# A change to a kernel

A Trainium2 kernel in raw Bass. Each change is traced through the code before it is run; then its result is given, and at the end why.

## The inputs

From the reference program:

~~~python
kernel_name = 'mk_conv_preact_d1_conv_nchw32_8ffce0'
~~~

The reference program's inputs, by name, type and shape:

~~~text
x: float32 [4, 32, 384, 196]
L0_conv_fc1_w: float32 [1536, 384]
L0_conv_fc1_b: float32 [1536]
L0_conv_fc1_gamma: float32 [1536]
L0_conv_fc1_beta: float32 [1536]
L0_conv_fc2_w: float32 [384, 1536]
L0_conv_fc2_b: float32 [384]
L0_conv_fc2_gamma: float32 [384]
L0_conv_fc2_beta: float32 [384]
~~~

## The kernel

This version passes the check below.

~~~python
from contextlib import ExitStack
import concourse.bass as bass
from concourse import mybir
F32 = mybir.dt.float32
F16 = mybir.dt.float16
F8 = mybir.dt.float8e4
I32 = mybir.dt.int32
ALU = mybir.AluOpType
ACT = mybir.ActivationFunctionType
AX = mybir.AxisListType
T, B, C, H, N = 4, 32, 384, 1536, 196
P = 128
PAIR = 2
G = B // PAIR
PN = PAIR * N
TN = T * PN
KC = C // P
HC = H // P
HP = HC // 2
TAU = 1.5
EPS = 1e-5
KEEP = 1.0 - 1.0 / TAU
XRING = 4
SPIKE_RING = 3
STAGES = 4
UNITS = 6
W_PARTS = {(2, t): (0, t) for t in range(4)}
W_PARTS.update({(5, t): (1, t) for t in range(KC)})
W1_PART = HC // 4
RESIDS = 3
LAST = G - 3
EARLY = LAST - 4
def pair_of(s):
    return (s + G - XRING) % G
ENDS = G - LAST
JOBS = [(s, m) for s in range(LAST) for m in range(HC)]
JOBS += [(s, m) for s in range(LAST, G) for m in range(4)]
JOBS += [(s, m) for m in range(4, HC) for s in range(LAST, G)]
END_JOBS = ENDS * HC
FIRST = 4
PIECES = T * FIRST
JOB = {sm: j for j, sm in enumerate(JOBS)}
FINAL = [max(i for i in range(END_JOBS) if JOBS[LAST * HC + i][1] // 2 == q) for q in range(HP)]
UNIT_LOADS = {7: 0, 9: 1, 13: 2, 16: 3, 19: 4, 22: 5, 25: 6, 28: 7, 31: 8, 34: 9}
def spiking_mlp(nc, x, fc1_w, fc1_b, fc1_gamma, fc1_beta, fc2_w, fc2_b, fc2_gamma, fc2_beta, out):
    with ExitStack() as ctx:
        def sb(name, shape, dt):
            return ctx.enter_context(nc.sbuf_tensor(name, shape, dt))
        def sem(name):
            return ctx.enter_context(nc.semaphore(name))
        ctx.enter_context(nc.allow_non_contiguous_dma(reason="per-channel parameters, a few KB"))
        w2_hi = sb("w2_hi", [P, HC, C], F16)
        w2_lo = sb("w2_lo", [P, HC, C], F16)
        ident = sb("ident", [P, P], F32)
        ones = sb("ones", [P, P], F32)
        eps = sb("eps", [P, 2], F32)
        affine1 = sb("affine1", [P, G, 2 * T * KC], F32)
        par1 = sb("par1", [P, 3, HC], F32)
        par2 = sb("par2", [P, 3, KC], F32)
        scale1 = sb("scale1", [P, 2, HC], F32)
        fixed = sb("fixed", [P, 4, HC], F32)
        beta1 = sb("beta1", [P, KC], F32)[:, :]
        scale2 = sb("scale2", [P, 2, KC], F32)
        affine2 = sb("affine2", [P, 2, HC], F32)
        tiny = sb("tiny", [P, 12, HC], F32)
        h_moments = sb("h_moments", [P, HC, 2], F32)
        XT = T * KC * PN
        x_mem = sb("x_mem", [P, XRING * XT], F32)
        x_ring = x_mem[:, :].rearrange("p (r t b k n) -> p r t b k n", r=XRING, t=T, b=PAIR, k=KC)
        hid = x_mem[:, :].rearrange("p (u m n) -> p u m n", u=UNITS, m=2)
        SPIKES = KC * TN // 4
        WORDS = 2 * KC * H // 2 + HC * G * T * 6 + SPIKE_RING * SPIKES + STAGES * TN + KC * PN
        mem = sb("mem", [P, WORDS], F32)
        o = 0
        w1_hi = mem[:, o:o + KC * H // 2].bitcast(F16).rearrange("p (k h) -> p k h", k=KC)
        o += KC * H // 2
        w1_lo = mem[:, o:o + KC * H // 2].bitcast(F16).rearrange("p (k h) -> p k h", k=KC)
        o += KC * H // 2
        over_w1 = o
        h_stats = mem[:, o:o + HC * G * T * 6].rearrange("p (m s v) -> p m s v", m=HC, v=6)
        h_triplets = h_stats.rearrange("p m s (e v) -> p m (s e) v", v=3)
        o += HC * G * T * 6
        spikes1 = mem[:, o:o + SPIKE_RING * SPIKES].bitcast(F8).rearrange("p (r k n) -> p r k n", r=SPIKE_RING, k=KC)
        o += SPIKE_RING * SPIKES
        stage = mem[:, o:o + STAGES * TN].rearrange("p (r n) -> p r n", r=STAGES)
        o += STAGES * TN
        lif1_state = mem[:, o:o + KC * PN]
        SP2 = HC * TN // 4
        spikes2_mem = sb("spikes2_mem", [P, SP2], F32)
        spikes2 = [v.bitcast(F8).rearrange("p (m n) -> p m n", m=HC) for v in (spikes2_mem[:, :], mem[:, 0:SP2])]
        lif2_state = sb("lif2_state", [P, 2, 2 * PN], F32)
        resid = mem[:, SP2:SP2 + RESIDS * KC * TN].rearrange("p (r u k n) -> p r u k n", r=RESIDS, u=T * PAIR, k=KC)
        assert SP2 + RESIDS * KC * TN <= WORDS
        o = over_w1
        w1_nat = mem[:, o:o + HC * C].rearrange("p (m c) -> p m c", m=HC)
        o += HC * C
        w2_nat = mem[:, o:o + KC * H].rearrange("p (k h) -> p k h", k=KC)
        o += KC * H
        w_turned = mem[:, o:o + 4 * 512].rearrange("p (r n) -> p r n", r=4)
        assert o + 4 * 512 <= WORDS
        NS = G * T * KC
        stats = spikes2_mem[:, 0:6 * NS]
        mu, m2, tmp_a, tmp_b = (spikes2_mem[:, (6 + i) * NS:(7 + i) * NS] for i in range(4))
        gn_mean, gn_var, gn_rstd, gn_tmp, gn_shift = (
            spikes2_mem[:, 10 * NS + i * G * T:10 * NS + (i + 1) * G * T] for i in range(5))
        h_spill = nc.dram_tensor("h_spill", (G, HC, P, TN), F32, kind="Internal").ap()
        psum = ctx.enter_context(nc.psum_tensor("psum", [P, 8, 512], F32))
        halves = psum[:, :, :].rearrange("p (f t) n -> p f t n", f=2)[:, :, :, 0:PN]
        by_sample = psum[:, :, :].rearrange("p (f t) (b n) -> p f (t b) n", f=2, b=PAIR)[:, :, :, 0:N]
        GN_BANK = 6
        w_loaded = [[sem(f"w1_loaded{i}") for i in range(4)], [sem(f"w2_loaded{i}") for i in range(KC)]]
        w_peaks = sem("w_peaks")
        par1_loaded = sem("par1_loaded")
        par2_loaded = sem("par2_loaded")
        consts_set = sem("consts_set")
        w_scales = sem("w_scales")
        w_scaled = sem("w_scaled")
        w_transposed = sem("w_transposed")
        w_hi_set = sem("w_hi_set")
        w_lo_set = sem("w_lo_set")
        x_loaded = [[sem(f"x_loaded{r}_{t}") for t in range(T)] for r in range(XRING)]
        x_free = sem("x_free")
        dve_step = sem("dve_step")
        gn_sums = sem("gn_sums")
        bn_sums = sem("bn_sums")
        var_out = sem("var_out")
        root_in = sem("root_in")
        root_out = sem("root_out")
        affine1_ready = sem("affine1_ready")
        y_act = sem("y_act")
        lif1_step = sem("lif1_step")
        y_dve = sem("y_dve")
        first_spikes = sem("first_spikes")
        first_done = sem("first_done")
        first_read = sem("first_read")
        spikes1_ready = sem("spikes1_ready")
        g1_done = sem("g1_done")
        g1_read = sem("g1_read")
        h_counted = sem("h_counted")
        early_part = sem("early_part")
        h_stored = [sem(f"h_stored{r}") for r in range(STAGES)]
        affine2_ready = sem("affine2_ready")
        h_loaded = [sem(f"h_loaded{r}") for r in range(UNITS)]
        h_scaled = sem("h_scaled")
        lif2_step = [sem(f"lif2_step{c}") for c in range(2)]
        spikes2_ready = sem("spikes2_ready")
        g2_done = sem("g2_done")
        g2_read = sem("g2_read")
        final_done = sem("final_done")
        final_read = sem("final_read")
        resid_loaded = [sem(f"resid_loaded{r}") for r in range(RESIDS)]
        resid_added = [[sem(f"resid_added{r}_{t}") for t in range(T)] for r in range(RESIDS)]
        resid_biased = sem("resid_biased")
        stored = [sem(f"stored{r}") for r in range(RESIDS)]
        def w_part(n, i):
            if n == 0:
                rows = slice(i * W1_PART, (i + 1) * W1_PART)
                return w1_nat[:, rows, :], fc1_w.rearrange("(m p) c -> p m c", p=P)[:, rows, :], rows
            return w2_nat[:, i:i + 1, :], fc2_w.rearrange("(p k) h -> p k h", k=KC)[:, i:i + 1, :], slice(i, i + 1)
        def dram(a, t, g):
            return a[t, g * PAIR:(g + 1) * PAIR, :, :].rearrange("b (p k) n -> p b (k n)", k=KC)
        block = ctx.enter_context(nc.Block())
        @block.sync
        def _(sp):
            def load_piece(g, r, t):
                sp.dma_start(x_ring[:, r, t, :, :, :].rearrange("p b k n -> p b (k n)"), dram(x, t, g)
                             ).then_inc(x_loaded[r][t], 16)
            def load_tile(g, r):
                for t in range(T):
                    load_piece(g, r, t)
            for g in range(G):
                if g >= XRING:
                    sp.wait_ge(x_free, g - XRING + 1)
                for t in range(T):
                    load_piece(g, g % XRING, t)
                    if (g, t) in W_PARTS:
                        n, i = W_PARTS[g, t]
                        here, there, rows = w_part(n, i)
                        sp.dma_start(here, there).then_inc(w_loaded[n][i], 16)
            def reload(s):
                if s < G:
                    sp.wait_ge(spikes1_ready, s - XRING + 1)
                    load_tile(pair_of(s), s % XRING)
            def store_hidden(j):
                s, m = JOBS[j]
                if j < FIRST:
                    sp.wait_ge(first_read, PIECES - FIRST + j + 1)
                else:
                    sp.wait_ge(g1_read, j + 1 - FIRST)
                sp.dma_start(h_spill[s, m, :, :], stage[:, j % STAGES, :]).then_inc(h_stored[j % STAGES], 16)
            def load_hidden(u):
                n, q = u // HP, u % HP
                if n >= G:
                    return
                for s, m in ((n, 2 * q), (n, 2 * q + 1)):
                    j = JOB[s, m]
                    sp.wait_ge(h_stored[j % STAGES], 16 * (j // STAGES + 1))
                if u < UNITS:
                    sp.wait_ge(spikes1_ready, G)
                else:
                    sp.wait_ge(spikes2_ready, u - UNITS + 1)
                sp.dma_start(hid[:, u % UNITS, :, :], h_spill[n, 2 * q:2 * q + 2, :, :].rearrange("m p n -> p m n")
                             ).then_inc(h_loaded[u % UNITS], 16)
            def load_resid(n):
                sp.wait_ge(stored[n % RESIDS], 16 * T * (n // RESIDS))
                for t in range(T):
                    sp.dma_start(resid[:, n % RESIDS, t * PAIR:(t + 1) * PAIR, :, :].rearrange("p b k n -> p b (k n)"),
                                 dram(x, t, pair_of(n))).then_inc(resid_loaded[n % RESIDS], 16)
            def store_result(n, t):
                sp.dma_start(dram(out, t, pair_of(n)),
                             resid[:, n % RESIDS, t * PAIR:(t + 1) * PAIR, :, :].rearrange("p b k n -> p b (k n)")
                             ).then_inc(stored[n % RESIDS], 16)
            reload(XRING)
            for s in range(LAST):
                if s == 1:
                    for i, v in enumerate((fc1_b, fc1_gamma, fc1_beta)):
                        sp.dma_start(par1[:, i, :], v.rearrange("(m p) -> p m", p=P)).then_inc(par1_loaded, 16)
                for m in range(HC):
                    store_hidden(JOB[s, m])
                    if m == 8:
                        reload(s + 1 + XRING)
            for i in range(END_JOBS):
                store_hidden(LAST * HC + i)
                if i in UNIT_LOADS:
                    load_hidden(UNIT_LOADS[i])
            sp.wait_ge(affine2_ready, HP)
            for r in range(STAGES):
                sp.wait_ge(h_stored[r], 16 * len(JOBS) // STAGES)
            load_hidden(UNITS + 4)
            load_hidden(UNITS + 5)
            for n in range(1, G):
                load_hidden((n + 1) * HP)
                load_hidden((n + 1) * HP + 1)
                load_hidden((n + 1) * HP + 2)
                load_hidden((n + 1) * HP + 3)
                for t in range(T):
                    sp.wait_ge(resid_added[(n - 1) % RESIDS][t], 16 * ((n - 1) // RESIDS + 1))
                    store_result(n - 1, t)
                load_hidden((n + 1) * HP + 4)
                load_hidden((n + 1) * HP + 5)
                if n == G - 2:
                    load_resid(G - 1)
            for t in range(T):
                sp.wait_ge(final_read, t + 1)
                store_result(G - 1, t)
            for r in range(RESIDS):
                sp.wait_ge(stored[r], 16 * T * len(range(r, G, RESIDS)))
        @block.scalar
        def _(act):
            for i, v in enumerate((fc2_b, fc2_gamma, fc2_beta)):
                act.dma_start(par2[:, i, :], v.rearrange("(p k) -> p k", k=KC)).then_inc(par2_loaded, 16)
            act.wait_ge(w_scales, 1)
            for m in range(HC):
                act.activation(w1_nat[:, m, :], w1_nat[:, m, :], ACT.Copy, scale=scale1[:, 0, m:m + 1]
                               ).then_inc(w_scaled, 1)
            act.wait_ge(w_scales, 2)
            for k in range(KC):
                act.activation(w2_nat[:, k, :], w2_nat[:, k, :], ACT.Copy, scale=scale2[:, 0, k:k + 1]
                               ).then_inc(w_scaled, 1)
            for q in range(9 + HC):
                act.wait_ge(w_transposed, q + 1)
                if q >= 4:
                    act.wait_ge(w_lo_set, q - 3)
                if q < 9:
                    cols, high = 512, w1_hi[:, q // 3, (q % 3) * 512:(q % 3 + 1) * 512]
                else:
                    cols, high = C, w2_hi[:, q - 9, :]
                act.activation(w_turned[:, q % 4, 0:cols], psum[:, q % 4, 0:cols], ACT.Copy).then_inc(w_hi_set, 1)
                act.activation(high, psum[:, q % 4, 0:cols], ACT.Copy).then_inc(w_hi_set, 1)
            act.wait_ge(consts_set, 4)
            act.activation(eps[:, 1:2], eps[:, 0:1], ACT.Sqrt)
            act.wait_ge(gn_sums, 4)
            act.activation(gn_rstd, psum[:, GN_BANK + 1, 0:G * T], ACT.Sqrt, scale=0.25 / C, bias=eps[:, 0:1]
                           ).then_inc(root_out, 1)
            act.activation(gn_var, psum[:, GN_BANK + 1, 0:G * T], ACT.Identity, scale=0.25 / C, bias=eps[:, 0:1]
                           ).then_inc(var_out, 1)
            act.wait_ge(bn_sums, 1)
            act.activation(tiny[:, 3, 0:KC], tiny[:, 7, 0:KC], ACT.Sqrt, scale=0.25 / (G * T), bias=eps[:, 0:1]
                           ).then_inc(root_out, 1)
            def normalise(s, e):
                t, k = e // KC, e % KC
                r, g = s % XRING, pair_of(s)
                act.wait_ge(affine1_ready, 1 if s == 0 else 2 if s < XRING else 3)
                act.wait_ge(x_loaded[r][t], 16 * (G // XRING + s // XRING))
                act.activation(x_ring[:, r, t, :, k, :], x_ring[:, r, t, :, k, :], ACT.Identity,
                               scale=affine1[:, g, e:e + 1], bias=affine1[:, g, T * KC + e:T * KC + e + 1]
                               ).then_inc(y_act, 1)
            def keep_hidden(j):
                act.wait_ge(g1_done, j + 1 - FIRST)
                if j >= STAGES:
                    act.wait_ge(h_counted, j - STAGES + 1)
                    act.wait_ge(h_stored[j % STAGES], 16 * (j // STAGES))
                act.activation(stage[:, j % STAGES, :].rearrange("p (t n) -> p t n", t=T), halves[:, j % 2, :, :], ACT.Copy
                               ).then_inc(g1_read, 1)
            def scale_hidden(u, i):
                n, m = u // HP, 2 * (u % HP) + i
                act.wait_ge(affine2_ready, u + 1 if n == 0 else HP)
                act.wait_ge(h_loaded[u % UNITS], 16 * (u // UNITS + 1))
                act.activation(hid[:, u % UNITS, i, :], hid[:, u % UNITS, i, :], ACT.Identity,
                               scale=affine2[:, 0, m:m + 1], bias=affine2[:, 1, m:m + 1]).then_inc(h_scaled, 1)
            def keep_pieces(t):
                for m in range(FIRST):
                    i = t * FIRST + m
                    act.wait_ge(first_done, i + 1)
                    act.activation(stage[:, m, t * PN:(t + 1) * PN], halves[:, i // T % 2, i % T, :], ACT.Copy
                                   ).then_inc(first_read, 1)
            normalise(0, 0)
            for e in range(KC, 3 * KC):
                normalise(0, e)
            keep_pieces(0)
            for e in range(3 * KC, T * KC):
                normalise(0, e)
            keep_pieces(1)
            for e in range(T * KC // 2):
                normalise(1, e)
            keep_pieces(2)
            for e in range(T * KC // 2, T * KC):
                normalise(1, e)
            keep_pieces(3)
            for s in range(LAST):
                for m in range(HC):
                    if JOB[s, m] >= FIRST:
                        keep_hidden(JOB[s, m])
                    if s < LAST - 1:
                        normalise(s + 2, m)
                    elif m < HC // 2:
                        normalise(s + 2, 2 * m)
                        normalise(s + 2, 2 * m + 1)
            def affine2_root(q):
                at = slice(2 * q, 2 * q + 2)
                act.wait_ge(root_in, q + 1)
                act.activation(tiny[:, 3, at], tiny[:, 2, at], ACT.Sqrt).then_inc(root_out, 1)
            for i in range(END_JOBS):
                keep_hidden(LAST * HC + i)
                if i < T * KC // 2:
                    normalise(G - 1, 2 * i)
                    normalise(G - 1, 2 * i + 1)
                for q in range(HP):
                    if i == FINAL[q] + 2:
                        affine2_root(q)
                    if i == FINAL[q] + 3:
                        scale_hidden(q, 0)
                    if i == FINAL[q] + 4:
                        scale_hidden(q, 1)
            affine2_root(HP - 1)
            for i in range(2):
                scale_hidden(HP - 1, i)
            def result(n, k):
                e = n * KC + k
                act.wait_ge(g2_done, e + 1)
                if k == 0 and n >= RESIDS:
                    act.wait_ge(stored[n % RESIDS], 16 * T * (n // RESIDS))
                act.activation(resid[:, n % RESIDS, :, k, :], by_sample[:, e % 2, :, :], ACT.Identity,
                               scale=scale2[:, 1, k:k + 1], bias=par2[:, 0, k:k + 1]).then_inc(g2_read, 1)
            for r in range(STAGES):
                act.wait_ge(h_stored[r], 16 * len(JOBS) // STAGES)
            act.wait_ge(affine2_ready, HP)
            for n in range(G - 1):
                for k in range(KC):
                    for u in ((n + 1) * HP + 2 * k, (n + 1) * HP + 2 * k + 1):
                        for i in range(2):
                            scale_hidden(u, i)
                    if k > 0:
                        result(n, k - 1)
                result(n, KC - 1)
            act.wait_ge(resid_loaded[(G - 1) % RESIDS], 16 * T)
            for k in range(KC):
                v = resid[:, (G - 1) % RESIDS, :, k, :]
                act.activation(v, v, ACT.Identity, scale=1.0, bias=par2[:, 0, k:k + 1]).then_inc(resid_biased, 1)
        @block.vector
        def _(dve):
            count = [0]
            def link(ins):
                count[0] += 1
                ins.then_inc(dve_step, 1)
                dve.wait_ge(dve_step, count[0])
            def weight_peak(n, i):
                here, _, rows = w_part(n, i)
                dve.wait_ge(w_loaded[n][i], 16)
                dve.tensor_reduce(tiny[:, n, rows], here, AX.X, ALU.max, apply_absolute_value=True).then_inc(w_peaks, 1)
            def weight_scales(n, sc, rows):
                dve.wait_ge(w_peaks, 4 if n == 0 else 4 + KC)
                big = tiny[:, n, 0:rows]
                link(dve.tensor_scalar(big, big, 2.0 ** -100, None, ALU.max))
                expo = tiny[:, 2 + n, 0:rows].bitcast(I32)
                link(dve.tensor_scalar(expo, big.bitcast(I32), 0x7F800000, None, ALU.bitwise_and))
                link(dve.tensor_scalar(sc[:, 0, :].bitcast(I32), expo, -1.0, float(268 << 23), ALU.mult, ALU.add))
                link(dve.tensor_scalar(sc[:, 1, :].bitcast(I32), expo, float(-(14 << 23)), None, ALU.add))
                dve.sem_inc(w_scales, 1)
            for g in range(G):
                r = g % XRING
                for t in range(T):
                    dve.wait_ge(x_loaded[r][t], 16 * (g // XRING + 1))
                    for k in range(KC):
                        e = (g * T + t) * KC + k
                        ins = dve.bn_stats(stats[:, 6 * e:6 * e + 6], x_ring[:, r, t, :, k, :])
                    if t == T - 1:
                        ins.then_inc(x_free, 1)
                    if (g, t) in W_PARTS:
                        n, i = W_PARTS[g, t]
                        weight_peak(n, i)
                        if n == 0 and i == 3:
                            weight_scales(0, scale1, HC)
                        if n == 1 and i == KC - 1:
                            weight_scales(1, scale2, KC)
                            dve.wait_ge(par2_loaded, 48)
                            link(dve.tensor_scalar(beta1, par2[:, 2, :], 1.0 / TAU, None, ALU.mult))
            dve.wait_ge(x_free, G)
            def by_chunk(v):
                return v.rearrange("p (s k) -> p s k", k=KC)
            def by_tile(v):
                return v.rearrange("p (g t) -> p g t", g=G)
            def over_chunks(v):
                return v.unsqueeze(2).to_broadcast([P, G * T, KC])
            def over_slots(v):
                return v.unsqueeze(1).to_broadcast([P, G * T, KC])
            def newton_rsqrt(dst, var, tmp, n):
                dve.wait_ge(root_out, n)
                link(dve.reciprocal(dst, dst))
                link(dve.scalar_tensor_tensor(out=tmp, in0=dst, scalar=-0.5, in1=dst, op0=ALU.mult, op1=ALU.mult))
                dve.wait_ge(var_out, 1)
                link(dve.tensor_tensor(tmp, tmp, var, ALU.mult))
                link(dve.scalar_tensor_tensor(out=dst, in0=tmp, scalar=1.5, in1=dst, op0=ALU.add, op1=ALU.mult))
            st = stats.rearrange("p (s v) -> p v s", v=6)
            sums = psum[:, GN_BANK, 0:G * T]
            link(dve.tensor_tensor(mu, st[:, 1, :], st[:, 4, :], ALU.add))
            dve.sem_inc(gn_sums, 1)
            link(dve.tensor_tensor(tmp_a, st[:, 1, :], st[:, 4, :], ALU.subtract))
            link(dve.tensor_tensor(tmp_a, tmp_a, tmp_a, ALU.mult))
            link(dve.tensor_tensor(m2, st[:, 2, :], st[:, 5, :], ALU.add))
            link(dve.scalar_tensor_tensor(out=m2, in0=tmp_a, scalar=PN / 4.0, in1=m2, op0=ALU.mult, op1=ALU.add))
            dve.wait_ge(gn_sums, 2)
            link(dve.scalar_tensor_tensor(out=by_chunk(mu), in0=over_chunks(sums), scalar=-1.0 / C, in1=by_chunk(mu),
                                          op0=ALU.mult, op1=ALU.add))
            link(dve.tensor_tensor(tmp_a, mu, mu, ALU.mult))
            link(dve.scalar_tensor_tensor(out=tmp_a, in0=m2, scalar=4.0 / PN, in1=tmp_a, op0=ALU.mult, op1=ALU.add))
            dve.sem_inc(gn_sums, 1)
            link(dve.tensor_scalar(gn_mean, sums, 0.5 / C, None, ALU.mult))
            newton_rsqrt(gn_rstd, gn_var, gn_tmp, 1)
            bn_sum, bn_var, bn_rstd, bn_tmp, bn_scale, bn_square, bn_shift = (tiny[:, i, 0:KC] for i in (1, 2, 3, 4, 5, 7, 8))
            link(dve.tensor_tensor(by_chunk(mu), by_chunk(mu), over_chunks(gn_rstd), ALU.mult))
            link(dve.tensor_reduce(bn_sum, mu.rearrange("p (s k) -> p k s", k=KC), AX.X, ALU.add))
            link(dve.tensor_tensor(gn_tmp, gn_rstd, gn_rstd, ALU.mult))
            link(dve.scalar_tensor_tensor(out=by_chunk(tmp_a), in0=over_slots(bn_sum), scalar=-1.0 / (G * T),
                                          in1=by_chunk(mu), op0=ALU.mult, op1=ALU.add))
            link(dve.tensor_tensor(by_chunk(tmp_b), by_chunk(m2), over_chunks(gn_tmp), ALU.mult))
            link(dve.tensor_tensor(tmp_a, tmp_a, tmp_a, ALU.mult))
            link(dve.scalar_tensor_tensor(out=tmp_a, in0=tmp_b, scalar=4.0 / PN, in1=tmp_a, op0=ALU.mult, op1=ALU.add))
            link(dve.tensor_reduce(bn_square, tmp_a.rearrange("p (s k) -> p k s", k=KC), AX.X, ALU.add))
            dve.sem_inc(bn_sums, 1)
            link(dve.tensor_scalar(bn_var, bn_square, 0.25 / (G * T), EPS, ALU.mult, ALU.add))
            link(dve.scalar_tensor_tensor(out=gn_shift, in0=gn_mean, scalar=-1.0, in1=gn_rstd, op0=ALU.mult, op1=ALU.mult))
            newton_rsqrt(bn_rstd, bn_var, bn_tmp, 2)
            link(dve.scalar_tensor_tensor(out=bn_scale, in0=bn_rstd, scalar=1.0 / TAU, in1=par2[:, 1, :],
                                          op0=ALU.mult, op1=ALU.mult))
            link(dve.scalar_tensor_tensor(out=bn_shift, in0=bn_sum, scalar=-0.5 / (G * T), in1=bn_scale,
                                          op0=ALU.mult, op1=ALU.mult))
            link(dve.tensor_tensor(bn_shift, bn_shift, beta1, ALU.add))
            def set_affine1(g0, g1):
                shape = [P, g1 - g0, T, KC]
                scale, shift = (affine1[:, g0:g1, i * T * KC:(i + 1) * T * KC].rearrange("p g (t k) -> p g t k", k=KC)
                                for i in range(2))
                rstd, moved = (by_tile(v)[:, g0:g1, :].unsqueeze(3).to_broadcast(shape) for v in (gn_rstd, gn_shift))
                gain1, offset1 = (v.unsqueeze(1).unsqueeze(1).to_broadcast(shape) for v in (bn_scale, bn_shift))
                dve.tensor_tensor(scale, rstd, gain1, ALU.mult).then_inc(dve_step, 1)
                dve.tensor_tensor(shift, moved, gain1, ALU.mult).then_inc(dve_step, 1)
                count[0] += 2
                dve.wait_ge(dve_step, count[0])
                dve.tensor_tensor(shift, shift, offset1, ALU.add).then_inc(affine1_ready, 1)
            set_affine1(pair_of(0), pair_of(0) + 1)
            set_affine1(pair_of(1), G)
            set_affine1(0, pair_of(0))
            inv = scale1[:, 1, :]
            bias, gamma, beta = par1[:, 0, :], par1[:, 1, :], par1[:, 2, :]
            inv_squared, gain, inv_gain, offset = (fixed[:, i, :] for i in range(4))
            HALF = KC * N
            LIF1_OPS = 2 * PAIR * (T - 1)
            def lif1(s, i):
                r = s % XRING
                t, b = i // (2 * PAIR), i % PAIR
                here = x_ring[:, r, t, b, :, :].rearrange("p k n -> p (k n)")
                after = x_ring[:, r, t + 1, b, :, :].rearrange("p k n -> p (k n)")
                state = lif1_state[:, b * HALF:(b + 1) * HALF]
                if i >= 2:
                    dve.wait_ge(lif1_step, s * LIF1_OPS + i - 1)
                if i % (2 * PAIR) < PAIR:
                    if t == 0:
                        dve.wait_ge(y_act, (s * T + 1) * KC - (KC - 1))
                    ins = dve.scalar_tensor_tensor(out=state, in0=here, scalar=1.0, in1=here,
                                                   op0=ALU.is_lt, op1=ALU.mult)
                else:
                    dve.wait_ge(y_act, (s * T + t + 2) * KC - (KC - 1))
                    ins = dve.scalar_tensor_tensor(out=after, in0=state, scalar=KEEP, in1=after,
                                                   op0=ALU.mult, op1=ALU.add)
                ins.then_inc(lif1_step, 1)
            def fire1(s):
                if s >= SPIKE_RING:
                    dve.wait_ge(g1_done, (s - SPIKE_RING + 1) * HC - FIRST)
                dve.wait_ge(lif1_step, (s + 1) * LIF1_OPS)
                dve.tensor_scalar(spikes1[:, s % SPIKE_RING, :, :].rearrange("p k (u n) -> p u k n", n=N),
                                  x_ring[:, s % XRING, :, :, :, :].rearrange("p t b k n -> p (t b) k n"),
                                  1.0, None, ALU.is_ge, saturate=False).then_inc(spikes1_ready, 1)
            def count_hidden(j):
                s, m = JOBS[j]
                if j >= FIRST:
                    dve.wait_ge(g1_read, j + 1 - FIRST)
                for t in range(T):
                    if j < FIRST:
                        dve.wait_ge(first_read, t * FIRST + j + 1)
                    ins = dve.bn_stats(h_stats[:, m, s * T + t, :], stage[:, j % STAGES, t * PN:(t + 1) * PN])
                ins.then_inc(h_counted, 1)
            dve.wait_ge(w_lo_set, 9 + HC)
            g, r = pair_of(0), 0
            for k in range(1, KC):
                dve.wait_ge(x_loaded[r][0], 16 * (G // XRING))
                dve.tensor_scalar(x_ring[:, r, 0, :, k, :], x_ring[:, r, 0, :, k, :], affine1[:, g, k:k + 1],
                                  affine1[:, g, T * KC + k:T * KC + k + 1], ALU.mult, ALU.add).then_inc(y_dve, 1)
            dve.wait_ge(y_dve, KC - 1)
            for t in range(T):
                if t == 0:
                    dve.wait_ge(y_act, 1)
                else:
                    dve.wait_ge(lif1_step, 2 * PAIR * t)
                dve.tensor_scalar(spikes1[:, 0, :, :].rearrange("p k (u n) -> p u k n", n=N)[:, t * PAIR:(t + 1) * PAIR, :, :],
                                  x_ring[:, r, t, :, :, :], 1.0, None, ALU.is_ge, saturate=False
                                  ).then_inc(first_spikes if t < T - 1 else spikes1_ready, 1)
                if t < T - 1:
                    for i in range(2 * PAIR * t, 2 * PAIR * (t + 1)):
                        lif1(0, i)
            def gather_early(m):
                late = h_triplets[:, m, 8 * EARLY - 1, :]
                link(dve.bn_aggr(h_moments[:, m, :], h_triplets[:, m, 0:8 * EARLY, :].rearrange("p s v -> p (s v)")))
                dve.memset(late[:, 0:1], float(EARLY * TN)).then_inc(early_part, 1)
                dve.tensor_copy(late[:, 1:2], h_moments[:, m, 0:1]).then_inc(early_part, 1)
                dve.tensor_scalar(late[:, 2:3], h_moments[:, m, 1:2], float(EARLY * TN), None, ALU.mult
                                  ).then_inc(early_part, 1)
            for s in range(LAST - 1):
                if s == EARLY - 1:
                    dve.wait_ge(par1_loaded, 48)
                    link(dve.tensor_tensor(inv_squared, inv, inv, ALU.mult))
                    link(dve.tensor_scalar(gain, gamma, 1.0 / TAU, None, ALU.mult))
                    link(dve.tensor_tensor(inv_gain, gain, inv, ALU.mult))
                    link(dve.tensor_scalar(offset, beta, 1.0 / TAU, None, ALU.mult))
                for m in range(HC):
                    count_hidden(JOB[s, m])
                    if s >= EARLY and m % 3 == 2:
                        if s == EARLY and m == 2:
                            dve.wait_ge(h_counted, EARLY * HC)
                        gather_early((s - EARLY) * 4 + m // 3)
                    if m < LIF1_OPS // 2:
                        lif1(s + 1, 2 * m)
                        lif1(s + 1, 2 * m + 1)
                    elif m == LIF1_OPS // 2:
                        fire1(s + 1)
            for m in range(HC):
                count_hidden(JOB[LAST - 1, m])
                if m < 4:
                    for i in range(3 * m, 3 * m + 3):
                        lif1(LAST, i)
                elif m == 4:
                    fire1(LAST)
                elif m < 9:
                    for i in range(3 * (m - 5), 3 * (m - 5) + 3):
                        lif1(LAST + 1, i)
                elif m == 9:
                    fire1(LAST + 1)
            chain_ops = [0, 0]
            def lif2(u, c, i):
                t = i // 2
                v = hid[:, u % UNITS, :, :]
                here, after = v[:, :, t * PN:(t + 1) * PN], v[:, :, (t + 1) * PN:(t + 2) * PN]
                state = lif2_state[:, c, :].rearrange("p (m n) -> p m n", m=2)
                if i == 0:
                    dve.wait_ge(h_scaled, 2 * (u + 1))
                if chain_ops[c]:
                    dve.wait_ge(lif2_step[c], chain_ops[c])
                if i % 2 == 0:
                    ins = dve.scalar_tensor_tensor(out=state, in0=here, scalar=1.0, in1=here,
                                                   op0=ALU.is_lt, op1=ALU.mult)
                else:
                    ins = dve.scalar_tensor_tensor(out=after, in0=state, scalar=KEEP, in1=after,
                                                   op0=ALU.mult, op1=ALU.add)
                ins.then_inc(lif2_step[c], 1)
                chain_ops[c] += 1
            def fire2(u, c):
                n, q = u // HP, u % HP
                dve.wait_ge(lif2_step[c], chain_ops[c])
                if n == 1 and q == 0:
                    dve.wait_ge(g1_done, len(JOBS) - FIRST)
                if n >= 2 and q == 0:
                    dve.wait_ge(g2_done, (n - 1) * KC)
                dve.tensor_scalar(spikes2[n % 2][:, 2 * q:2 * q + 2, :], hid[:, u % UNITS, :, :], 1.0, None, ALU.is_ge,
                                  saturate=False).then_inc(spikes2_ready, 1)
            t2, t3, t4, t5, t6 = (tiny[:, i, :] for i in (2, 3, 4, 5, 6))
            def moments(q):
                at = slice(2 * q, 2 * q + 2)
                for m in range(2 * q, 2 * q + 2):
                    link(dve.bn_aggr(h_moments[:, m, :], h_triplets[:, m, 8 * EARLY - 1:, :].rearrange("p s v -> p (s v)")))
                link(dve.tensor_tensor(t2[:, at], h_moments[:, at, 1], inv_squared[:, at], ALU.mult))
                link(dve.tensor_scalar(t2[:, at], t2[:, at], EPS, None, ALU.add))
                dve.sem_inc(root_in, 1)
                link(dve.tensor_tensor(t5[:, at], h_moments[:, at, 0], inv[:, at], ALU.mult))
                link(dve.tensor_tensor(t5[:, at], t5[:, at], bias[:, at], ALU.add))
                link(dve.tensor_tensor(t5[:, at], bias[:, at], t5[:, at], ALU.subtract))
            def set_affine2(q):
                at = slice(2 * q, 2 * q + 2)
                newton_rsqrt(t3[:, at], t2[:, at], t4[:, at], 3 + q)
                link(dve.tensor_tensor(affine2[:, 0, at], t3[:, at], inv_gain[:, at], ALU.mult))
                link(dve.tensor_tensor(t6[:, at], t3[:, at], gain[:, at], ALU.mult))
                link(dve.tensor_tensor(t5[:, at], t5[:, at], t6[:, at], ALU.mult))
                link(dve.tensor_tensor(affine2[:, 1, at], t5[:, at], offset[:, at], ALU.add))
                dve.sem_inc(affine2_ready, 1)
            for i in range(END_JOBS):
                count_hidden(LAST * HC + i)
                if i < LIF1_OPS // 2:
                    lif1(G - 1, 2 * i)
                    lif1(G - 1, 2 * i + 1)
                elif i == LIF1_OPS // 2:
                    fire1(G - 1)
                for q in range(HP):
                    if i == FINAL[q]:
                        dve.wait_ge(h_counted, LAST * HC + i + 1)
                        dve.wait_ge(early_part, 3 * HC)
                        moments(q)
                    if i == FINAL[q] + 2:
                        set_affine2(q)
                    if FINAL[q] + 4 <= i < FINAL[q] + 7:
                        lif2(q, q % 2, 2 * (i - FINAL[q] - 4))
                        lif2(q, q % 2, 2 * (i - FINAL[q] - 4) + 1)
                    if i == FINAL[q] + 7:
                        fire2(q, q % 2)
            fire2(4, 0)
            set_affine2(HP - 1)
            for i in range(6):
                lif2(5, 1, i)
            fire2(5, 1)
            def result(n, k):
                e = n * KC + k
                dve.wait_ge(g2_done, e + 1)
                dve.wait_ge(resid_biased, k + 1)
                dve.scalar_tensor_tensor(out=resid[:, n % RESIDS, :, k, :], in0=by_sample[:, e % 2, :, :],
                                         scalar=scale2[:, 1, k:k + 1], in1=resid[:, n % RESIDS, :, k, :],
                                         op0=ALU.mult, op1=ALU.add).then_inc(g2_read, 1)
            for n in range(1, G):
                for g in range(3):
                    u = n * HP + 2 * g
                    for i in range(6):
                        lif2(u, 0, i)
                        lif2(u + 1, 1, i)
                    fire2(u, 0)
                    fire2(u + 1, 1)
            result(G - 1, 0)
            result(G - 1, 1)
            k, n = KC - 1, G - 1
            half = (n * KC + k) % 2
            dve.wait_ge(resid_biased, KC)
            for t in range(T):
                at_t = slice(t * PAIR, (t + 1) * PAIR)
                dve.wait_ge(final_done, t + 1)
                dve.scalar_tensor_tensor(out=resid[:, n % RESIDS, at_t, k, :], in0=by_sample[:, half, at_t, :],
                                         scalar=scale2[:, 1, k:k + 1], in1=resid[:, n % RESIDS, at_t, k, :],
                                         op0=ALU.mult, op1=ALU.add).then_inc(final_read, 1)
        @block.gpsimd
        def _(pool):
            pool.memset(ones[:, :], 1.0).then_inc(consts_set, 1)
            pool.memset(ident[:, :], 0.0).then_inc(consts_set, 1)
            pool.wait_ge(consts_set, 2)
            pool.affine_select(out=ident[:, :], in_=ident[:, :], compare_op=ALU.not_equal, fill=1.0, base=0,
                               pattern=[[-1, P]], channel_multiplier=1).then_inc(consts_set, 1)
            pool.memset(eps[:, 0:1], EPS).then_inc(consts_set, 1)
            for q in range(9 + HC):
                pool.wait_ge(w_hi_set, 2 * (q + 1))
                if q < 9:
                    cols, at_w = 512, (slice(None), q // 3, slice((q % 3) * 512, (q % 3 + 1) * 512))
                    high, low = w1_hi[at_w], w1_lo[at_w]
                else:
                    cols, high, low = C, w2_hi[:, q - 9, :], w2_lo[:, q - 9, :]
                pool.tensor_tensor(low, w_turned[:, q % 4, 0:cols], high, ALU.subtract).then_inc(w_lo_set, 1)
            for n in range(G - 1):
                pool.wait_ge(g2_read, (n + 1) * KC)
                for t in range(T):
                    pool.dma_start(resid[:, n % RESIDS, t * PAIR:(t + 1) * PAIR, :, :].rearrange("p b k n -> p b (k n)"),
                                   dram(x, t, pair_of(n)), accum_op=ALU.add).then_inc(resid_added[n % RESIDS][t], 16)
        @block.tensor
        def _(pe):
            pe.wait_ge(consts_set, 3)
            for q in range(9 + HC):
                if q >= 4:
                    pe.wait_ge(w_hi_set, 2 * (q - 3))
                if q < 9:
                    pe.wait_ge(w_scaled, 4 * (q % 3 + 1))
                    for i in range(4):
                        ins = pe.transpose(psum[:, q % 4, i * P:(i + 1) * P],
                                           w1_nat[:, 4 * (q % 3) + i, q // 3:C:KC], ident[:, :])
                else:
                    pe.wait_ge(w_scaled, HC + KC)
                    m = q - 9
                    for k in range(KC):
                        ins = pe.transpose(psum[:, q % 4, k * P:(k + 1) * P], w2_nat[:, k, m * P:(m + 1) * P],
                                           ident[:, :])
                ins.then_inc(w_transposed, 1)
            for n, v in enumerate((mu, tmp_a)):
                pe.wait_ge(gn_sums, 2 * n + 1)
                for k in range(KC):
                    ins = pe.matmul(psum[:, GN_BANK + n, 0:G * T], ones[:, :], v.rearrange("p (s k) -> p k s", k=KC)[:, k, :],
                                    start=(k == 0), stop=(k == KC - 1))
                ins.then_inc(gn_sums, 1)
            pe.wait_ge(w_hi_set, 2 * (9 + HC))
            pe.wait_ge(w_lo_set, 9 + HC)
            for i in range(PIECES):
                t, m = i // FIRST, i % FIRST
                if m == 0 and t < T - 1:
                    pe.wait_ge(first_spikes, t + 1)
                elif m == 0:
                    pe.wait_ge(spikes1_ready, 1)
                if i >= 8:
                    pe.wait_ge(first_read, i - 7)
                n = 0
                for w in (w1_hi, w1_lo):
                    for k in range(KC):
                        ins = pe.matmul(halves[:, i // T % 2, i % T, :], w[:, k, m * P:(m + 1) * P],
                                        spikes1[:, 0, k, t * PN:(t + 1) * PN], start=(n == 0), stop=(n == 2 * KC - 1))
                        n += 1
                ins.then_inc(first_done, 1)
            for j, (s, m) in enumerate(JOBS):
                if j < FIRST:
                    continue
                if m == 0 or s >= LAST:
                    pe.wait_ge(spikes1_ready, s + 1)
                if j < FIRST + 2:
                    pe.wait_ge(first_read, PIECES - T * (FIRST + 1 - j))
                else:
                    pe.wait_ge(g1_read, j - 1 - FIRST)
                n = 0
                for w in (w1_hi, w1_lo):
                    for k in range(KC):
                        for t in range(T):
                            ins = pe.matmul(halves[:, j % 2, t, :], w[:, k, m * P:(m + 1) * P],
                                            spikes1[:, s % SPIKE_RING, k, t * PN:(t + 1) * PN],
                                            start=(n == 0), stop=(n == 2 * KC - 1))
                        n += 1
                ins.then_inc(g1_done, 1)
            def second_product(n, k, q0, q1, times=range(T)):
                e = n * KC + k
                if q0 == 0:
                    if e < 2:
                        pe.wait_ge(g1_read, len(JOBS) - FIRST - 1 + e)
                    else:
                        pe.wait_ge(g2_read, e - 1)
                pe.wait_ge(spikes2_ready, n * HP + q1)
                for m in range(2 * q0, 2 * q1):
                    for w in (w2_hi, w2_lo):
                        for t in times:
                            ins = pe.matmul(by_sample[:, e % 2, t * PAIR:(t + 1) * PAIR, :], w[:, m, k * P:(k + 1) * P],
                                            spikes2[n % 2][:, m, t * PN:(t + 1) * PN],
                                            start=(m == 0 and w is w2_hi), stop=(m == HC - 1 and w is w2_lo))
                return ins
            for n in range(G):
                for q in range(0, HP, 2):
                    for k in range(2):
                        ins = second_product(n, k, q, q + 2)
                        if q + 2 == HP:
                            ins.then_inc(g2_done, 1)
                if n < G - 1:
                    second_product(n, 2, 0, HP).then_inc(g2_done, 1)
                else:
                    for t in range(T):
                        second_product(n, 2, 0, HP, (t,)).then_inc(final_done, 1)
_INS = ["x", "L0_conv_fc1_w", "L0_conv_fc1_b", "L0_conv_fc1_gamma", "L0_conv_fc1_beta",
        "L0_conv_fc2_w", "L0_conv_fc2_b", "L0_conv_fc2_gamma", "L0_conv_fc2_beta"]
def kernel(**inputs):
    import numpy as np
    import concourse.bacc as bacc
    from concourse.bass_utils import run_bass_kernel_spmd
    nc = bacc.Bacc("TRN2", target_bir_lowering=False, num_devices=1)
    arrays, args = {}, []
    for name in _INS:
        a = np.ascontiguousarray(inputs[name])
        arrays[f"in_{name}"] = a
        args.append(nc.dram_tensor(f"in_{name}", a.shape, mybir.dt.from_np(a.dtype), kind="ExternalInput").ap())
    args.append(nc.dram_tensor("out_0", (T, B, C, N), F32, kind="ExternalOutput").ap())
    spiking_mlp(nc, *args)
    r = run_bass_kernel_spmd(nc, [arrays], core_ids=[0])
    return r.results[0]["out_0"]
~~~

## The check

Each version is built for the chip and then run in the instruction-level simulator with its race detector on. The run must end, and the outputs must be finite and agree with the reference within bounds. A version can fail by a data race, a semaphore race, a deadlock, NaN or inf, wrong values, a read of memory that it has not written, or a refusal by the build. The simulator fills memory that was never written with NaN and refuses most reads of bytes that still belong to an earlier tile. The race detector takes semaphore waits and drains, with what follows from them, as order. Queue order serves between TensorE's matmuls and transposes, except in the row-tile case below; on another engine it does not order a compute instruction's write after an earlier compute instruction's read, whatever the distance. It also counts as data races, when nothing orders them, two engines on one PSUM bank and 32-partition quadrant, reads included; two matmuls from different row tiles of one tiling mode into one bank and quadrant; and two Pool instructions in which different Q7 cores both read or both write the same 16 partitions, the cores being counted from each operand's start partition. A wait on an engine's compute instruction covers its earlier compute instructions. Most reads of SBUF or PSUM bytes last written under another tensor's name are refused, padding included.

## Change 1, to the kernel above

~~~diff
--- before.py
+++ after.py
@@ -27,6 +27,7 @@
 W_PARTS = {(2, t): (0, t) for t in range(4)}
 W_PARTS.update({(5, t): (1, t) for t in range(KC)})
 W1_PART = HC // 4
+W_SCALED = (4, 7)
 RESIDS = 3
 LAST = G - 3
 EARLY = LAST - 4
@@ -109,7 +110,7 @@
         by_sample = psum[:, :, :].rearrange("p (f t) (b n) -> p f (t b) n", f=2, b=PAIR)[:, :, :, 0:N]
         GN_BANK = 6
         w_loaded = [[sem(f"w1_loaded{i}") for i in range(4)], [sem(f"w2_loaded{i}") for i in range(KC)]]
-        w_peaks = sem("w_peaks")
+        w_summed = sem("w_summed")
         par1_loaded = sem("par1_loaded")
         par2_loaded = sem("par2_loaded")
         consts_set = sem("consts_set")
@@ -152,6 +153,7 @@
         resid_added = [[sem(f"resid_added{r}_{t}") for t in range(T)] for r in range(RESIDS)]
         resid_biased = sem("resid_biased")
         stored = [sem(f"stored{r}") for r in range(RESIDS)]
+        magnitudes = spikes2_mem[:, 11 * NS:11 * NS + H]
         def w_part(n, i):
             if n == 0:
                 rows = slice(i * W1_PART, (i + 1) * W1_PART)
@@ -249,10 +251,22 @@
         def _(act):
             for i, v in enumerate((fc2_b, fc2_gamma, fc2_beta)):
                 act.dma_start(par2[:, i, :], v.rearrange("(p k) -> p k", k=KC)).then_inc(par2_loaded, 16)
+            def sum_magnitudes(n, i):
+                here, _, rows = w_part(n, i)
+                act.wait_ge(w_loaded[n][i], 16)
+                for j, row in enumerate(range(rows.start, rows.stop)):
+                    if n or row:
+                        act.wait_ge(w_summed, n * HC + row)
+                    act.activation(magnitudes[:, 0:here.shape[2]], here[:, j, :], ACT.Abs,
+                                   accum_out=tiny[:, n, row:row + 1]).then_inc(w_summed, 1)
+            for i in range(4):
+                sum_magnitudes(0, i)
             act.wait_ge(w_scales, 1)
             for m in range(HC):
                 act.activation(w1_nat[:, m, :], w1_nat[:, m, :], ACT.Copy, scale=scale1[:, 0, m:m + 1]
                                ).then_inc(w_scaled, 1)
+            for i in range(KC):
+                sum_magnitudes(1, i)
             act.wait_ge(w_scales, 2)
             for k in range(KC):
                 act.activation(w2_nat[:, k, :], w2_nat[:, k, :], ACT.Copy, scale=scale2[:, 0, k:k + 1]
@@ -374,12 +388,8 @@
                 count[0] += 1
                 ins.then_inc(dve_step, 1)
                 dve.wait_ge(dve_step, count[0])
-            def weight_peak(n, i):
-                here, _, rows = w_part(n, i)
-                dve.wait_ge(w_loaded[n][i], 16)
-                dve.tensor_reduce(tiny[:, n, rows], here, AX.X, ALU.max, apply_absolute_value=True).then_inc(w_peaks, 1)
             def weight_scales(n, sc, rows):
-                dve.wait_ge(w_peaks, 4 if n == 0 else 4 + KC)
+                dve.wait_ge(w_summed, HC if n == 0 else HC + KC)
                 big = tiny[:, n, 0:rows]
                 link(dve.tensor_scalar(big, big, 2.0 ** -100, None, ALU.max))
                 expo = tiny[:, 2 + n, 0:rows].bitcast(I32)
@@ -396,12 +406,10 @@
                         ins = dve.bn_stats(stats[:, 6 * e:6 * e + 6], x_ring[:, r, t, :, k, :])
                     if t == T - 1:
                         ins.then_inc(x_free, 1)
-                    if (g, t) in W_PARTS:
-                        n, i = W_PARTS[g, t]
-                        weight_peak(n, i)
-                        if n == 0 and i == 3:
+                    if t == T - 1:
+                        if g == W_SCALED[0]:
                             weight_scales(0, scale1, HC)
-                        if n == 1 and i == KC - 1:
+                        if g == W_SCALED[1]:
                             weight_scales(1, scale2, KC)
                             dve.wait_ge(par2_loaded, 48)
                             link(dve.tensor_scalar(beta1, par2[:, 2, :], 1.0 / TAU, None, ALU.mult))
@@ -468,8 +476,6 @@
                 dve.wait_ge(dve_step, count[0])
                 dve.tensor_tensor(shift, shift, offset1, ALU.add).then_inc(affine1_ready, 1)
             set_affine1(pair_of(0), pair_of(0) + 1)
-            set_affine1(pair_of(1), G)
-            set_affine1(0, pair_of(0))
             inv = scale1[:, 1, :]
             bias, gamma, beta = par1[:, 0, :], par1[:, 1, :], par1[:, 2, :]
             inv_squared, gain, inv_gain, offset = (fixed[:, i, :] for i in range(4))
@@ -524,6 +530,10 @@
                 dve.tensor_scalar(spikes1[:, 0, :, :].rearrange("p k (u n) -> p u k n", n=N)[:, t * PAIR:(t + 1) * PAIR, :, :],
                                   x_ring[:, r, t, :, :, :], 1.0, None, ALU.is_ge, saturate=False
                                   ).then_inc(first_spikes if t < T - 1 else spikes1_ready, 1)
+                if t == 1:
+                    set_affine1(pair_of(1), G)
+                elif t == T - 1:
+                    set_affine1(0, pair_of(0))
                 if t < T - 1:
                     for i in range(2 * PAIR * t, 2 * PAIR * (t + 1)):
                         lif1(0, i)
~~~

### Trace

1. Hunks in order.
 - `W_SCALED = (4, 7)` is a new constant.
 - `w_peaks` becomes `w_summed`.
 - `magnitudes` is a new view of `spikes2_mem`.
 - ScalarE gains `sum_magnitudes` (Abs with `accum_out` into `tiny[:, n, row]`): four calls before `w_scales` 1, and three before `w_scales` 2.
 - VectorE loses `weight_peak` with its `w_loaded` waits. `weight_scales` waits on `w_summed` at 12 or 15.
 - The scale calls move to the end of g = 4 and g = 7.
 - The second and third `set_affine1` calls move from just after the first into the loop that makes the first spikes, at t = 1 and t = 3.

2. Sizes. G = 16, T = 4, KC = 3, HC = 12, so NS = 192, PN = 392 and TN = 1568. `SP2` = 12·1568/4 = 4704 words. `magnitudes` covers words 2112 to 3648, which is in bounds. The gn views start at 1920 with 64 words each, so `gn_tmp` (2112–2176) and `gn_shift` (2176–2240) lie under `magnitudes`. Can ScalarE still be writing there when VectorE uses them? `dve.wait_ge(w_summed, HC + KC)` at g = 7 covers all fifteen Abs instructions, and both gn views are first written after g = 15. The overlap is ordered, and the tensor name is the same.

3. `w_summed`. Row 0 of n = 0 waits for nothing. Row 5 waits for 5, row 11 for 11, and for n = 1 rows 0, 1, 2 wait for 12, 13, 14. Each write of `magnitudes` therefore follows the previous one's completion. Only ScalarE increments the semaphore, and VectorE's thresholds 12 and 15 are exact totals. Widths are 384 for n = 0 and 1536 = H for n = 1, so the scratch fits.

4. In-place scaling of `w1_nat` after the Abs reads. Queue order does not order that write after the read, but `act.wait_ge(w_scales, 1)` follows VectorE's wait for `w_summed` 12. For `w2_nat`, `w_scales` 2 follows 15. The removed VectorE waits on `w_loaded` matter only where VectorE touches those bytes again. It does so after `dve.wait_ge(w_lo_set, 9 + HC)`, which descends from the ScalarE waits.

5. Values. The scale's biased exponent is 268 − E, so it is 2^(141−E). A row's sum of magnitudes is at least its maximum, so scaled weights stay below 2^15 and fp16 does not overflow. With a sum a few hundred times the maximum, the largest scaled weight is near 2^6 or 2^7. The high part has 11 bits and the low part about 11 more, with fp16's subnormal step 2^-24 far below. `inv` uses the same exponent, so the product is undone exactly. The Trainium skill's page "ScalarE: Activation LUTs" says abs is in every table set. Per-row `accum_out` is a `[P, 1]` fp32 column, and the Trainium skill's page "ScalarE activation tables" says the accumulator output adds results along the free dimension. Nothing printed shows a seed being needed.

6. Deadlock around the weights. The w1 parts are loaded in g = 2, with no `x_free` wait. `weight_scales(0)` at g = 4 comes after `x_free` reaches 5. The w2 parts are loaded in g = 5, which needs `x_free` 2. ScalarE reaches them after `w_scales` 1, and VectorE asks for 15 at g = 7. There is no cycle.

7. Deadlock around the moved `set_affine1` calls. `normalise(0, …)` needs `affine1_ready` 1. After e = 0 and 3 to 8, `y_act` is 7. VectorE's `lif1` asks 1 and 4 at t = 0, and 7 at t = 1. The second call is issued at t = 1, before `normalise(1, …)` needs 2. `keep_pieces(1)` needs `first_spikes` 2, incremented just before that call. The third call comes at t = 3, and the value 3 is first needed by `normalise(4, …)` in the s = 2 round. All are met.

8. Order after the first `set_affine1(12, 13)`. Its first two instructions increment `dve_step` and are awaited. The last, `dve.tensor_tensor(shift, shift, offset1, ALU.add).then_inc(affine1_ready, 1)`, is not awaited within the call. Who reads that shift on VectorE? The loop `for k in range(1, KC)` does, with `affine1[:, g, T * KC + k:T * KC + k + 1]` and g = 12, as a per-partition scalar.
 Before the change, the next two calls stood between them. Each waited on `dve_step` at a count from instructions issued after that add, which covered it.

9. Which waits now lie between the add and the read? First `dve.wait_ge(w_lo_set, 9 + HC)`. This comes from Pool, whose increments descend from `w_hi_set` on ScalarE's 21-step loop and from PE transposes. ScalarE runs that loop before its first `affine1_ready` wait, so no path starts at the add. Then `dve.wait_ge(x_loaded[r][0], 16 * (G // XRING))`, with r = 0 and value 64. That comes from the DMA of g = 12, issued after `x_free` 9, far earlier. No `dve_step` wait and no `affine1_ready` wait remains on VectorE here.

10. Does queue order close this? The Trainium skill's "VectorE: DVE Perf Modes" page says the drain does not make a same-engine read after write safe, and that a `[P,1]` value used as the next instruction's scalar operand is read stale. Between the add and the k = 1 read stand only waits, which run on the sequencer and name other events. The scale half is safe because its `dve_step` was awaited. The shift half is unordered. At k = 1 the read is of column 13 of `affine1[:, 12]`, and at k = 2 of column 14; both were written by the add.

11. Remaining places. The moved calls write `affine1[:, 13:16]` and `[:, 0:12]`, disjoint from row 12. Their inputs `bn_scale` (`tiny` row 5), `bn_shift` (row 8), `gn_rstd` and `gn_shift` are rewritten only later. Final adds of those calls are read only by ScalarE, behind `affine1_ready` 2 and 3. For `normalise(0, 0)`, ScalarE waits for 1, so its own read is covered.

12. Weighing. The unordered pair in steps 8 to 10 does not depend on the schedule. Scratch, semaphore totals and fp16 range all hold. Stale shifts would also disturb values, but the missing order is met first, so a data race on `affine1` is expected.

Verdict before the run: it fails with a data race (chance of passing: 5 in 100).

### Result

The version failed with a data race.

~~~text
RaceCondition: Single-core race (core 0)
READ(affine1) without proper synchronization with prior op WRITE(affine1) which is DVE instruction #234, but this READ is only synchronized with DVE instructions through #233.
Prior Instruction I-3658 : DVE TensorTensor wait:S[dve_step]>=41 out=[dt.float32@affine1_set+300:[[384, 128], [1, 12]]] in=[dt.float32@affine1_set+300:[[384, 128], [1, 12]], dt.float32@tiny_set+96:[[144, 128], [1, 1], [0, 4], [1, 3]]] op=AluOpType.add  update:S[affine1_ready]++1
Current Instruction I-3661 : DVE TensorScalarPtr wait:S[x_loaded0_0]>=64 out=[dt.float32@x_mem_set+196:[[18816, 128], [588, 2], [1, 196]]] in=[dt.float32@x_mem_set+196:[[18816, 128], [588, 2], [1, 196]], dt.float32@affine1_set+289:[[384, 128], [1, 1]], dt.float32@affine1_set+301:[[384, 128], [1, 1]]] op0=AluOpType.mult reverse0=False op1=AluOpType.add reverse1=False apply_transpose=False is_tensor_scalar_addr=False is_scalar_tensor_tensor=False is_tensor_tensor_scan=False negate_second_output=False  update:S[y_dve]++1
~~~

## Trying a fix

Steps 8 to 10 found it. Instruction #234 (I-3658) is the first call's final add, writing `affine1` from element 300. I-3661, at k = 1, reads its shift at 301 and carries only the wait for `x_loaded0_0` at 64. The scale at 289 is covered, through #233.

~~~diff
--- before.py
+++ after.py
@@ -518,4 +518,5 @@
             dve.wait_ge(w_lo_set, 9 + HC)
             g, r = pair_of(0), 0
+            dve.wait_ge(affine1_ready, 1)
             for k in range(1, KC):
                 dve.wait_ge(x_loaded[r][0], 16 * (G // XRING))
~~~

The added wait needs `affine1_ready` at 1, which only the first call's add can supply; the other two increments come later on VectorE. It covers both k = 1 and k = 2 reads and cannot deadlock, since the add is already issued. The moved calls stay where the change put them. The remaining risk is a hidden fault in the new Abs sums, such as how `accum_out` is ordered or seeded, but their counts and scratch check out. Chance of passing: 89 in 100.

The patched version passed the check.

The run confirms that waiting for `affine1_ready` at 1 closes the race and that no second fault stood behind it in the simulator; the patched version was not run on a chip. The patch cures the fault and gives up no part of the change: VectorE only lets the first call's add complete before the k = 1 read, which needs its result. The `accum_out` doubt in the forecast did not show.

## Why change 1 failed

VectorE queue order does not make a read after a write safe: the check enforces this, and the Trainium skill's VectorE perf-mode page states it. In the passing kernel, `dve_step` waits of the two later `set_affine1` calls named instructions issued after the add and so covered it.

On a chip the same page measured stale `[P, 1]` scalar operands when the reader directly follows the writer. Here no VectorE instruction intervenes, so a stale shift is a real hazard whenever the two other waits are already met; not run.

The trace in hindsight. The forecast of a data race on `affine1` was right, and steps 8 to 10 decided it. The patched version keeps the ScalarE magnitude sums, the `w_summed` totals 12 and 15, the scratch at words 2112 to 3648 and the moved calls. Its pass supports steps 2 to 7 and 11 as far as the simulator goes. Step 12's remark that stale shifts would disturb values was not run.

To carry over. When calls are moved away from between a VectorE write and a VectorE read of the same bytes, list the semaphore waits that leave with them and check that one covering the write remains, above all for a `[P, 1]` scalar operand.
